# A change to a kernel

A Trainium2 kernel in raw Bass. Each change is traced through the code before it is run; then its result is given, and at the end why.

## The inputs

From the reference program:

~~~python
kernel_name = 'mk_rec_standalone_d1_rec_r8_6b59be'
_drawn_inputs = setup_inputs
def setup_inputs(seed: int=0):
    np.random.seed(seed)
    _w = jnp.asarray
    def _rec_inputs():
        import jax
        import jax.numpy as jnp
        _rk = jax.random.key(seed)
        r_user = jax.random.randint(jax.random.fold_in(_rk, 1), (2048,), 72, 499949, jnp.int32)
        r_item = jax.random.randint(jax.random.fold_in(_rk, 2), (2048,), 13, 99986, jnp.int32)
        return (r_user, r_item)
    r_user, r_item = _rec_inputs()
    def _L0_rec_setup():
        import jax, jax.numpy as jnp
        import numpy as np
        B = 2048
        USER_NUM = 62500
        ITEM_NUM = 12500
        D = 512
        DEEP = [512, 256, 128, 64]
        key = jax.random.key(seed)
        ks = jax.random.split(key, 12)
        s = 0.02
        inp = {'user': jax.random.randint(ks[0], (B,), 0, USER_NUM, dtype=jnp.int64 if jax.config.jax_enable_x64 else jnp.int32), 'item': jax.random.randint(ks[1], (B,), 0, ITEM_NUM, dtype=jnp.int64 if jax.config.jax_enable_x64 else jnp.int32), 'user_emb': jax.random.normal(ks[2], (USER_NUM, D // 2), dtype=jnp.float32) * s, 'item_emb': jax.random.normal(ks[3], (ITEM_NUM, D // 2), dtype=jnp.float32) * s, 'cw1': jax.random.normal(ks[4], (D,), dtype=jnp.float32) * s, 'cw2': jax.random.normal(ks[5], (D,), dtype=jnp.float32) * s, 'dW1': jax.random.normal(ks[6], (DEEP[0], DEEP[1]), dtype=jnp.float32) * s, 'db1': jnp.zeros((DEEP[1],), dtype=jnp.float32), 'dW2': jax.random.normal(ks[7], (DEEP[1], DEEP[2]), dtype=jnp.float32) * s, 'db2': jnp.zeros((DEEP[2],), dtype=jnp.float32), 'dW3': jax.random.normal(ks[8], (DEEP[2], DEEP[3]), dtype=jnp.float32) * s, 'db3': jnp.zeros((DEEP[3],), dtype=jnp.float32), 'Wo': jax.random.normal(ks[9], (D + DEEP[3], 1), dtype=jnp.float32) * s, 'bo': jnp.zeros((1,), dtype=jnp.float32)}
        return inp
    _L0_rec_all = _L0_rec_setup()
    _L0_rec_in = {k: v for k, v in _L0_rec_all.items() if k in ('user_emb', 'item_emb', 'cw1', 'cw2', 'dW1', 'db1', 'dW2', 'db2', 'dW3', 'db3', 'Wo', 'bo')}
    del _L0_rec_all
    return {'r_user': r_user, 'r_item': r_item, 'L0_rec_user_emb': _L0_rec_in['user_emb'], 'L0_rec_item_emb': _L0_rec_in['item_emb'], 'L0_rec_cw1': _L0_rec_in['cw1'], 'L0_rec_cw2': _L0_rec_in['cw2'], 'L0_rec_dW1': _L0_rec_in['dW1'], 'L0_rec_db1': _L0_rec_in['db1'], 'L0_rec_dW2': _L0_rec_in['dW2'], 'L0_rec_db2': _L0_rec_in['db2'], 'L0_rec_dW3': _L0_rec_in['dW3'], 'L0_rec_db3': _L0_rec_in['db3'], 'L0_rec_Wo': _L0_rec_in['Wo'], 'L0_rec_bo': _L0_rec_in['bo']}
def setup_inputs(seed=0):
    import zlib
    import numpy as np
    out = dict(_drawn_inputs(seed))
    spreads = {'L0_rec_db1': (0.0, 0.1), 'L0_rec_db2': (0.0, 0.1), 'L0_rec_db3': (0.0, 0.1)}
    factors = {'L0_rec_cw1': 27.056, 'L0_rec_cw2': 5.045, 'L0_rec_dW1': 8.0, 'L0_rec_dW2': 8.0}
    for name, (base, spread) in spreads.items():
        noise = np.random.default_rng([zlib.crc32(name.encode()), seed]).standard_normal(out[name].shape)
        drawn = base * np.exp(spread * noise) if base else spread * noise
        out[name] = jnp.asarray(drawn.astype(out[name].dtype))
    for name, factor in factors.items():
        out[name] = (out[name] * factor).astype(out[name].dtype)
    return out
~~~

## The kernel

This version passes the check below. Lines that stand in the diff are not repeated here, as marked.

~~~python
from contextlib import ExitStack
import concourse.bass as bass
from concourse import mybir
P = 128
def recommender(nc, user_ids, item_ids, user_emb, item_emb, cw1, cw2,
                dW1, db1, dW2, db2, dW3, db3, Wo, bo, scores):
    f32, f32r, i32 = mybir.dt.float32, mybir.dt.float32r, mybir.dt.int32
    ALU, ACT = mybir.AluOpType, mybir.ActivationFunctionType
    BATCH = user_ids.shape[0]
    HALF = user_emb.shape[1]
# ... lines 11 to 42 stand in the diff
        w2 = sb("w2", [P, C2, H2])
        w2_hi = sb("w2_hi", [P, C2, H2], f32r)
        w2_lo = sb("w2_lo", [P, C2, H2], f32r)
        w3 = sb("w3", [P, H3])
        R_DOT, R_B1, R_B2, R_B3, R_WOH = 0, DOTS * C1, DOTS * C1 + C2, DOTS * C1 + C2 + 1, DOTS * C1 + C2 + 2
        ROWS = R_WOH + 1
        vec_rows = sb("vec_rows", [P, P])
        vec = sb("vec", [P, ROWS])
        neg_b1 = sb("neg_b1", [P, C2])
# ... lines 52 to 101 stand in the diff
            sp.dma_start(vec_rows[R_B2:R_B3, :], row(db2)).then_inc(vec_landed, 16)
            sp.dma_start(vec_rows[R_DOT:R_DOT + C1, :], row(cw1)).then_inc(vec_landed, 16)
            sp.dma_start(vec_rows[R_DOT + C1:R_DOT + 2 * C1, :], row(cw2)).then_inc(vec_landed, 16)
# ... lines 105 to 112 stand in the diff
            sp.dma_start(scores.rearrange("(p t) -> p t", t=TILES), score[:, :]).then_inc(stored, 16)
            sp.wait_ge(stored, 16)
        @block.gpsimd
        def _(pool):
            pool.memset(ident[:, :], 0.0).then_inc(ident_zeroed, 1)
# ... lines 118 to 272 stand in the diff
            def vectors_to_columns():
                pe.wait_ge(vec_landed, 16 * 7)
                nc.tensor.transpose(h2p[:, 0:P], vec_rows[:, :], ident[:, :]).then_inc(vecT_done, 1)
            def fold_b1():
# ... lines 277 to 398 stand in the diff
def kernel(**inputs):
    import numpy as np
    import concourse.bacc as bacc
    from concourse.bass_utils import run_bass_kernel_spmd
    nc = bacc.Bacc("TRN2", target_bir_lowering=False, num_devices=1)
    arrays = {name: np.ascontiguousarray(inputs[name]) for name in INPUTS}
    args = [nc.dram_tensor(name, a.shape, mybir.dt.from_np(a.dtype), kind="ExternalInput").ap()
            for name, a in arrays.items()]
    batch = arrays["r_user"].shape[0]
    scores = nc.dram_tensor("scores", (batch,), mybir.dt.float32, kind="ExternalOutput").ap()
    recommender(nc, *args, scores)
    ran = run_bass_kernel_spmd(nc, [arrays], core_ids=[0])
    return ran.results[0]["scores"]
~~~

## The check

Each version is built for the chip and then run in the instruction-level simulator with its race detector on. The run must end, and the outputs must be finite and agree with the reference within bounds. A version can fail by a data race, a semaphore race, a deadlock, NaN or inf, wrong values, a read of memory that it has not written, or a refusal by the build. The simulator fills memory that was never written with NaN and refuses most reads of bytes that still belong to an earlier tile.

## Change 1, to the kernel above

~~~diff
--- before.py
+++ after.py
@@ -11,32 +11,39 @@
     D = 2 * HALF
     H1, H2, H3 = dW1.shape[1], dW2.shape[1], dW3.shape[1]
     TILES = BATCH // P
-    S = 2
-    N = S * P
-    BLOCKS = TILES // S
     CH = HALF // P
     C1 = D // P
     C2 = H1 // P
-    UNITS = 2 * BLOCKS
     TABLES = (user_emb, item_emb)
     DOTS = 3
+    Q = 32
+    BANK = 512
     WARM_UP = 14
-    Q = 32
+    SIZE = [2] + [4] * ((TILES - 4) // 4) + [2]
+    BLOCKS = len(SIZE)
+    FIRST = [sum(SIZE[:b]) for b in range(BLOCKS)]
+    LAST = BLOCKS - 1
+    def rows_of(b):
+        return SIZE[b] * P
+    def pieces(b, table):
+        per_table = SIZE[b] // 2
+        before = sum(SIZE[:b]) + table * per_table
+        return list(range(before, before + per_table))
     with ExitStack() as ctx:
         def sb(name, shape, dt=f32):
             return ctx.enter_context(nc.sbuf_tensor(name, shape, dt))
         def psum(name):
-            return ctx.enter_context(nc.psum_tensor(name, [P, 512], f32))
+            return ctx.enter_context(nc.psum_tensor(name, [P, BANK], f32))
         def sem(name):
             return ctx.enter_context(nc.semaphore(name))
         ids = sb("ids", [P, 2, TILES], i32)
         wrap = sb("wrap", [P, 2, TILES])
         wrapped = sb("wrapped", [P, 2, TILES])
         row_ids = sb("row_ids", [P, 2, TILES], i32)
-        x = sb("x", [P, UNITS, S, HALF])
-        xT = sb("xT", [P, UNITS, CH, N])
-        xT_hi = sb("xT_hi", [P, UNITS, CH, N], f32r)
-        xT_lo = sb("xT_lo", [P, UNITS, CH, N], f32r)
+        x = sb("x", [P, 2, TILES, HALF])
+        xT = sb("xT", [P, TILES * C1 * P])
+        xT_hi = sb("xT_hi", [P, TILES * C1 * P], f32r)
+        xT_lo = sb("xT_lo", [P, TILES * C1 * P], f32r)
         w1 = sb("w1", [P, C1, H1])
         w1_hi = sb("w1_hi", [P, C1, H1], f32r)
         w1_lo = sb("w1_lo", [P, C1, H1], f32r)
@@ -52,50 +59,57 @@
         b2_folded = sb("b2_folded", [P, 1])
         bo_all = sb("bo_all", [P, 1])
         dot_w = sb("dot_w", [P, C1, Q])
-        woh = sb("woh", [P, Q])
+        woh = sb("woh", [P, 2, 4])
+        pairs = sb("pairs", [P, 2, 4])
+        pick = sb("pick", [P, 4])
         ident = sb("ident", [P, P])
-        h1_hi = sb("h1_hi", [P, 2, C2, N], f32r)
-        h1_lo = sb("h1_lo", [P, 2, C2, N], f32r)
-        h2 = sb("h2", [P, 2, N])
-        h3 = sb("h3", [P, 2, N])
-        dots = sb("dots", [P, 2, P])
-        parts = sb("parts", [P, BLOCKS, S, 2, 4])
-        both = sb("both", [P, TILES, 4])
+        h1_hi = sb("h1_hi", [P, 2, C2, BANK], f32r)
+        h1_lo = sb("h1_lo", [P, 2, C2, BANK], f32r)
+        h2 = sb("h2", [P, 2, BANK])
+        h3 = sb("h3", [P, 2, BANK // 2])
+        dots = sb("dots", [P, 2, BANK])
+        rows = sb("rows", [P, TILES, 4])
         cross2 = sb("cross2", [P, TILES])
         cross = sb("cross", [P, TILES])
         score = sb("score", [P, TILES])
         tp = [psum("tp0"), psum("tp1")]
-        h1p = [[psum(f"h1p{buf}{n}") for n in range(C2)] for buf in range(2)]
-        h23_bank, dot_bank = psum("h23_bank"), psum("dot_bank")
-        h2p, h3p = h23_bank[:, 0:N], h23_bank[:, N:N + P]
-        last_part = h23_bank[:, N + P:N + P + S]
-        dotp, dotTp = dot_bank[:, 0:P], dot_bank[:, P:2 * P]
-        def dot_regions(b):
-            return (tp[0][:, 0:P], tp[0][:, P:2 * P]) if b == BLOCKS - 1 else (dotp, dotTp)
+        h1p = [psum("h1p0"), psum("h1p1"), psum("h1p2")]
+        h2p, dotp, mixed = psum("h2p"), psum("dotp"), psum("mixed")
+        h3p = mixed[:, 0:BANK // 2]
+        foldp = mixed[:, BANK - 1:BANK]
+        last_part = tp[1][:, 0:2]
+        def rowsp(b):
+            return tp[0][:, 0:4 * SIZE[b]] if b == LAST else mixed[:, BANK // 2:BANK // 2 + 4 * SIZE[b]]
+        def of_piece(tile, k):
+            return tile[:, k * BANK:(k + 1) * BANK]
+        def chunk(tile, b, c):
+            start = FIRST[b] * C1 * P + c * rows_of(b)
+            return tile[:, start:start + rows_of(b)]
         ids_landed = [sem("user_ids_landed"), sem("item_ids_landed")]
-        vec_landed, w1_landed = sem("vec_landed"), sem("w1_landed")
+        vec_landed = sem("vec_landed")
+        w1_landed = [sem("w1_user_landed"), sem("w1_item_landed")]
         w2_landed, w3_landed, bo_landed = sem("w2_landed"), sem("w3_landed"), sem("bo_landed")
-        x_landed = [sem(f"x_landed{k}") for k in range(UNITS)]
+        x_landed = [[sem(f"x{table}_{t}_landed") for t in range(TILES)] for table in range(2)]
         wrap_done, ids_ready = sem("wrap_done"), sem("ids_ready")
-        vec_zeroed = sem("vec_zeroed")
-        zeroed, ident_zeroed, ident_ready = sem("zeroed"), sem("ident_zeroed"), sem("ident_ready")
+        vec_zeroed, zeroed = sem("vec_zeroed"), sem("zeroed")
+        ident_zeroed, ident_ready = sem("ident_zeroed"), sem("ident_ready")
+        pairs_ready, pick_ready = sem("pairs_ready"), sem("pick_ready")
         vecT_done, vec_ready, cols_ready = sem("vecT_done"), sem("vec_ready"), sem("cols_ready")
         fold_done, b2_ready = sem("fold_done"), sem("b2_ready")
         w1_hi_ready, w1_lo_ready = sem("w1_hi_ready"), sem("w1_lo_ready")
         w2_hi_ready, w2_lo_ready = sem("w2_hi_ready"), sem("w2_lo_ready")
         xT_done, hi_ready, whole_ready, lo_ready = sem("xT_done"), sem("hi_ready"), sem("whole_ready"), sem("lo_ready")
         h1_done, h1_hi_ready, h1_lo_ready = sem("h1_done"), sem("h1_hi_ready"), sem("h1_lo_ready")
-        h2_done, h2_ready, h3_done = sem("h2_done"), sem("h2_ready"), sem("h3_done")
-        h3a_ready, h3b_ready = sem("h3a_ready"), sem("h3b_ready")
-        dots_done, dots_ready, dotsT_done, parts_ready = sem("dots_done"), sem("dots_ready"), sem("dotsT_done"), sem("parts_ready")
-        both_ready, cross2_ready, cross_ready, score_ready = sem("both_ready"), sem("cross2_ready"), sem("cross_ready"), sem("score_ready")
-        last_dots_done, last_part_done, stored = sem("last_dots_done"), sem("last_part_done"), sem("stored")
+        h2_done, h2_ready, h3_done, h3_ready = sem("h2_done"), sem("h2_ready"), sem("h3_done"), sem("h3_ready")
+        dots_done, dots_ready = sem("dots_done"), sem("dots_ready")
+        rows_done, rows_kept = sem("rows_done"), sem("rows_kept")
+        cross2_ready, cross_ready, score_ready = sem("cross2_ready"), sem("cross_ready"), sem("score_ready")
+        last_part_done, stored = sem("last_part_done"), sem("stored")
         block = ctx.enter_context(nc.Block())
         @block.sync
         def _(sp):
             sp.dma_start(ids[:, 0, :], user_ids.rearrange("(p t) -> p t", t=TILES)).then_inc(ids_landed[0], 16)
-            sp.dma_start(ids[:, 1, :], item_ids.rearrange("(p t) -> p t", t=TILES)).then_inc(ids_landed[1], 16)
-            sp.dma_start(w1[:, :, :], dW1.rearrange("(c p) n -> p c n", p=P)).then_inc(w1_landed, 16)
+            sp.dma_start(w1[:, 0:CH, :], dW1[0:HALF, :].rearrange("(c p) n -> p c n", p=P)).then_inc(w1_landed[0], 16)
             row = lambda v: v.rearrange("(r n) -> r n", n=P)
             sp.wait_ge(vec_zeroed, 1)
             sp.dma_start(vec_rows[R_B1:R_B2, :], row(db1)).then_inc(vec_landed, 16)
@@ -105,8 +119,8 @@
             sp.dma_start(vec_rows[R_DOT + 2 * C1:R_B1, :], Wo[0:D, :].rearrange("(r n) o -> r (n o)", n=P)).then_inc(vec_landed, 16)
             sp.dma_start(vec_rows[R_B3:R_WOH, :].rearrange("a (r n) -> a r n", n=H3),
                          db3.rearrange("(a r n) -> a r n", a=1, r=1).to_broadcast([1, P // H3, H3])).then_inc(vec_landed, 16)
-            sp.dma_start(vec_rows[R_WOH:ROWS, 0:H3], Wo[D:D + H3, :].rearrange("(r n) o -> r (n o)", n=H3)).then_inc(vec_landed, 16)
-            sp.dma_start(w2[:, :, :], dW2.rearrange("(c p) n -> p c n", p=P)).then_inc(w2_landed, 16)
+            sp.dma_start(vec_rows[R_WOH:ROWS, :].rearrange("a (r n) -> a r n", n=H3),
+                         Wo[D:D + H3, :].rearrange("(a r n) o -> a r (n o)", a=1, r=1).to_broadcast([1, P // H3, H3])).then_inc(vec_landed, 16)
             sp.dma_start(w3[:, :], dW3).then_inc(w3_landed, 16)
             sp.dma_start(bo_all[:, :], bo.rearrange("(a n) -> a n", a=1).to_broadcast([P, 1])).then_inc(bo_landed, 16)
             sp.wait_ge(score_ready, 2)
@@ -118,155 +132,155 @@
             pool.wait_ge(ident_zeroed, 1)
             pool.affine_select(out=ident[:, :], in_=ident[:, :], compare_op=ALU.not_equal, fill=1.0,
                                base=0, pattern=[[-1, P]], channel_multiplier=1).then_inc(ident_ready, 1)
-            for k in range(UNITS):
-                if k < 2:
-                    pool.wait_ge(ids_ready, k + 1)
-                for s in range(S):
-                    t = (k // 2) * S + s
-                    pool.indirect_dma_start(
-                        out=x[:, k, s, :], out_offset=None, in_=TABLES[k % 2],
-                        in_offset=bass.IndirectOffsetOnAxis(ap=row_ids[:, k % 2, t:t + 1], axis=0),
-                    ).then_inc(x_landed[k], 16)
+            for b in range(BLOCKS):
+                for table in range(2):
+                    if b == 0:
+                        pool.wait_ge(ids_ready, table + 1)
+                    for t in range(FIRST[b], FIRST[b] + SIZE[b]):
+                        pool.indirect_dma_start(
+                            out=x[:, table, t, :], out_offset=None, in_=TABLES[table],
+                            in_offset=bass.IndirectOffsetOnAxis(ap=row_ids[:, table, t:t + 1], axis=0),
+                        ).then_inc(x_landed[table][t], 16)
         @block.scalar
         def _(act):
+            act.dma_start(ids[:, 1, :], item_ids.rearrange("(p t) -> p t", t=TILES)).then_inc(ids_landed[1], 16)
+            act.dma_start(w1[:, CH:C1, :], dW1[HALF:D, :].rearrange("(c p) n -> p c n", p=P)).then_inc(w1_landed[1], 16)
+            act.dma_start(w2[:, :, :], dW2.rearrange("(c p) n -> p c n", p=P)).then_inc(w2_landed, 16)
             act.preload_act_table(ACT.Relu)
-            act.wait_ge(w1_landed, 16)
-            nc.scalar.activation(w1_hi[:, :, :], w1[:, :, :], ACT.Copy).then_inc(w1_hi_ready, 1)
-            def hi_of(k):
-                act.wait_ge(xT_done, k + 1)
-                nc.scalar.activation(xT_hi[:, k, :, :], tp[k % 2][:, :], ACT.Copy).then_inc(hi_ready, 1)
-            def whole_of(k):
-                act.wait_ge(lo_ready, k + 1)
-                nc.scalar.activation(xT[:, k, :, :], tp[k % 2][:, :], ACT.Copy).then_inc(whole_ready, 1)
+            def hi_of(b, table):
+                for k in pieces(b, table):
+                    act.wait_ge(xT_done, k + 1)
+                    nc.scalar.activation(of_piece(xT_hi, k), tp[k % 2][:, :], ACT.Copy).then_inc(hi_ready, 1)
+            def whole_of(b, table):
+                for k in pieces(b, table):
+                    act.wait_ge(lo_ready, k + 1)
+                    nc.scalar.activation(of_piece(xT, k), tp[k % 2][:, :], ACT.Copy).then_inc(whole_ready, 1)
+            def keep_dots(b):
+                act.wait_ge(dots_done, b + 1)
+                if b >= 2:
+                    act.wait_ge(rows_done, b - 1)
+                nc.scalar.activation(dots[:, b % 2, 0:rows_of(b)], dotp[:, 0:rows_of(b)], ACT.Copy).then_inc(dots_ready, 1)
             def keep_h2(b):
                 act.wait_ge(h2_done, b + 1)
                 if b == 0:
                     act.wait_ge(b2_ready, 1)
                 if b >= 2:
                     act.wait_ge(h3_done, b - 1)
-                nc.scalar.activation(h2[:, b % 2, :], h2p[:, 0:N], ACT.Relu, bias=b2_folded[:, 0:1]).then_inc(h2_ready, 1)
-            def keep_h3_first(b):
+                nc.scalar.activation(h2[:, b % 2, 0:rows_of(b)], h2p[:, 0:rows_of(b)], ACT.Relu,
+                                     bias=b2_folded[:, 0:1]).then_inc(h2_ready, 1)
+            def keep_h3(b):
                 act.wait_ge(h3_done, b + 1)
-                if b == 0:
-                    act.wait_ge(zeroed, 4)
-                if b >= 2:
-                    act.wait_ge(dots_done, b - 1)
-                nc.scalar.activation(h3[0:H3, b % 2, 0:P], h3p[0:H3, 0:P], ACT.Relu,
-                                     bias=vec[0:H3, R_B3:R_B3 + 1]).then_inc(h3a_ready, 1)
-            def keep_dots(b):
-                if b == BLOCKS - 1:
-                    act.wait_ge(last_dots_done, 1)
-                else:
-                    act.wait_ge(dots_done, b + 1)
-                if b >= 2:
-                    act.wait_ge(dotsT_done, b - 1)
-                nc.scalar.activation(dots[:, b % 2, :], dot_regions(b)[0], ACT.Copy).then_inc(dots_ready, 1)
-            hi_of(0)
+                if b >= 2:
+                    act.wait_ge(rows_done, b - 1)
+                nc.scalar.activation(h3[:, b % 2, 0:rows_of(b) // 2], h3p[:, 0:rows_of(b) // 2], ACT.Relu,
+                                     bias=vec[:, R_B3:R_B3 + 1]).then_inc(h3_ready, 1)
+            for table in range(2):
+                act.wait_ge(w1_landed[table], 16)
+                nc.scalar.activation(w1_hi[:, table * CH:(table + 1) * CH, :], w1[:, table * CH:(table + 1) * CH, :],
+                                     ACT.Copy).then_inc(w1_hi_ready, 1)
             act.wait_ge(w2_landed, 16)
             nc.scalar.activation(w2_hi[:, :, :], w2[:, :, :], ACT.Copy).then_inc(w2_hi_ready, 1)
-            whole_of(0)
+            act.wait_ge(vec_ready, 1)
+            hi_of(0, 0)
+            whole_of(0, 0)
             for b in range(BLOCKS):
-                if b >= 2:
-                    keep_dots(b - 2)
-                hi_of(2 * b + 1)
+                hi_of(b, 1)
+                whole_of(b, 1)
                 if b >= 1:
+                    keep_dots(b - 1)
                     keep_h2(b - 1)
-                whole_of(2 * b + 1)
-                if b + 1 < BLOCKS:
-                    hi_of(2 * b + 2)
+                if b < LAST:
+                    hi_of(b + 1, 0)
+                    whole_of(b + 1, 0)
                 if b >= 1:
-                    keep_h3_first(b - 1)
-                if b + 1 < BLOCKS:
-                    whole_of(2 * b + 2)
-            keep_dots(BLOCKS - 2)
-            keep_dots(BLOCKS - 1)
-            keep_h2(BLOCKS - 1)
-            keep_h3_first(BLOCKS - 1)
+                    keep_h3(b - 1)
+            keep_dots(LAST)
+            keep_h2(LAST)
+            keep_h3(LAST)
         @block.vector
         def _(dve):
             nc.vector.memset(vec_rows[:, :], 0.0).then_inc(vec_zeroed, 1)
             nc.vector.memset(dot_w[:, :, :], 0.0).then_inc(zeroed, 1)
-            nc.vector.memset(woh[:, :], 0.0).then_inc(zeroed, 1)
-            for buf in range(2):
-                nc.vector.memset(h3[H3:P, buf, :], 0.0).then_inc(zeroed, 1)
+            nc.vector.memset(woh[:, :, :], 0.0).then_inc(zeroed, 1)
             for table in range(2):
-                rows = TABLES[table].shape[0]
+                count = TABLES[table].shape[0]
                 dve.wait_ge(ids_landed[table], 16)
-                nc.vector.tensor_scalar(wrap[:, table, :], ids[:, table, :], 0.0, float(rows),
+                nc.vector.tensor_scalar(wrap[:, table, :], ids[:, table, :], 0.0, float(count),
                                         ALU.is_lt, ALU.mult).then_inc(wrap_done, 1)
                 dve.wait_ge(wrap_done, 2 * table + 1)
                 nc.vector.tensor_tensor(wrapped[:, table, :], wrap[:, table, :], ids[:, table, :], ALU.add).then_inc(wrap_done, 1)
                 dve.wait_ge(wrap_done, 2 * table + 2)
-                nc.vector.tensor_scalar(row_ids[:, table, :], wrapped[:, table, :], 0.0, float(rows - 1),
+                nc.vector.tensor_scalar(row_ids[:, table, :], wrapped[:, table, :], 0.0, float(count - 1),
                                         ALU.max, ALU.min).then_inc(ids_ready, 1)
+            dve.wait_ge(ident_ready, 1)
+            blocks_of_ident = ident[:, :].rearrange("p (c q) -> p c q", q=Q)
+            nc.vector.tensor_tensor(pairs[:, :, :], blocks_of_ident[:, 0:2, 0:4], blocks_of_ident[:, 2:4, 0:4], ALU.add).then_inc(pairs_ready, 1)
+            dve.wait_ge(pairs_ready, 1)
+            nc.vector.tensor_tensor(pick[:, :], pairs[:, 0, :], pairs[:, 1, :], ALU.add).then_inc(pick_ready, 1)
             def lo_of(k):
                 dve.wait_ge(hi_ready, k + 1)
-                nc.vector.tensor_tensor(xT_lo[:, k, :, :], tp[k % 2][:, :].rearrange("p (c n) -> p c n", c=CH),
-                                        xT_hi[:, k, :, :].bitcast(f32), ALU.subtract).then_inc(lo_ready, 1)
-            dve.wait_ge(w1_hi_ready, 1)
-            nc.vector.tensor_tensor(w1_lo[:, :, :], w1[:, :, :], w1_hi[:, :, :].bitcast(f32), ALU.subtract).then_inc(w1_lo_ready, 1)
+                nc.vector.tensor_tensor(of_piece(xT_lo, k), tp[k % 2][:, :], of_piece(xT_hi, k).bitcast(f32),
+                                        ALU.subtract).then_inc(lo_ready, 1)
+            def lo_of_table(b, table):
+                for k in pieces(b, table):
+                    lo_of(k)
+            for table in range(2):
+                dve.wait_ge(w1_hi_ready, table + 1)
+                nc.vector.tensor_tensor(w1_lo[:, table * CH:(table + 1) * CH, :], w1[:, table * CH:(table + 1) * CH, :],
+                                        w1_hi[:, table * CH:(table + 1) * CH, :].bitcast(f32), ALU.subtract).then_inc(w1_lo_ready, 1)
+            dve.wait_ge(w2_hi_ready, 1)
+            nc.vector.tensor_tensor(w2_lo[:, :, :], w2[:, :, :], w2_hi[:, :, :].bitcast(f32), ALU.subtract).then_inc(w2_lo_ready, 1)
             dve.wait_ge(vecT_done, 1)
             nc.vector.tensor_copy(vec[:, :], h2p[:, 0:ROWS]).then_inc(vec_ready, 1)
             dve.wait_ge(vec_ready, 1)
-            dve.wait_ge(zeroed, 4)
+            dve.wait_ge(zeroed, 2)
+            nc.vector.tensor_scalar(neg_b1[:, :], vec[:, R_B1:R_B2], -1.0, None, ALU.mult).then_inc(cols_ready, 1)
             nc.vector.tensor_copy(dot_w[:, :, 0:DOTS],
                                   vec[:, R_DOT:R_B1].rearrange("p (i c) -> p c i", c=C1)).then_inc(cols_ready, 1)
-            nc.vector.tensor_copy(woh[:, DOTS:DOTS + 1], vec[:, R_WOH:ROWS]).then_inc(cols_ready, 1)
-            nc.vector.tensor_scalar(neg_b1[:, :], vec[:, R_B1:R_B2], -1.0, None, ALU.mult).then_inc(cols_ready, 1)
-            dve.wait_ge(cols_ready, 3)
-            lo_of(0)
-            dve.wait_ge(w2_hi_ready, 1)
-            nc.vector.tensor_tensor(w2_lo[:, :, :], w2[:, :, :], w2_hi[:, :, :].bitcast(f32), ALU.subtract).then_inc(w2_lo_ready, 1)
-            def keep_h1(b):
-                for n in range(C2):
-                    dve.wait_ge(h1_done, C2 * b + n + 1)
-                    if b >= 2:
-                        dve.wait_ge(h2_done, b - 1)
-                    nc.vector.tensor_scalar(h1_hi[:, b % 2, n, :], h1p[b % 2][n][:, 0:N], neg_b1[:, n:n + 1], None,
-                                            ALU.max).then_inc(h1_hi_ready, 1)
-                    dve.wait_ge(h1_hi_ready, C2 * b + n + 1)
-                    nc.vector.scalar_tensor_tensor(h1_lo[:, b % 2, n, :], h1p[b % 2][n][:, 0:N], neg_b1[:, n:n + 1],
-                                                   h1_hi[:, b % 2, n, :].bitcast(f32),
-                                                   ALU.max, ALU.subtract).then_inc(h1_lo_ready, 1)
-            def keep_h3_second(b):
-                dve.wait_ge(h3_done, b + 1)
-                if b >= 2:
-                    dve.wait_ge(dots_done, b - 1)
-                nc.vector.tensor_scalar(h3[0:H3, b % 2, P:N], h3p[H3:P, 0:P], vec[H3:P, R_B3:R_B3 + 1], 0.0,
-                                        ALU.add, ALU.max).then_inc(h3b_ready, 1)
-            def keep_parts(b):
-                dve.wait_ge(dotsT_done, b + 1)
-                nc.vector.tensor_copy(parts[:, b, :, :, :],
-                                      dot_regions(b)[1].rearrange("p (s h q) -> p s h q", s=S, h=2)[:, :, :, 0:4]).then_inc(parts_ready, 1)
-            lo_of(1)
+            for half in range(2):
+                nc.vector.tensor_copy(woh[half * H3:(half + 1) * H3, half, DOTS:DOTS + 1],
+                                      vec[half * H3:(half + 1) * H3, R_WOH:ROWS]).then_inc(cols_ready, 1)
+            dve.wait_ge(cols_ready, 4)
+            lo_of_table(0, 0)
             dve.wait_ge(fold_done, 1)
-            nc.vector.tensor_tensor(b2_folded[:, :], h3p[:, 0:1], vec[:, R_B2:R_B3], ALU.add).then_inc(b2_ready, 1)
+            nc.vector.tensor_tensor(b2_folded[:, :], foldp, vec[:, R_B2:R_B3], ALU.add).then_inc(b2_ready, 1)
+            def keep_h1_hi(b, n):
+                dve.wait_ge(h1_done, C2 * b + n + 1)
+                if b >= 2:
+                    dve.wait_ge(h2_done, b - 1)
+                nc.vector.tensor_scalar(h1_hi[:, b % 2, n, 0:rows_of(b)], h1p[(C2 * b + n) % 3][:, 0:rows_of(b)],
+                                        neg_b1[:, n:n + 1], None, ALU.max).then_inc(h1_hi_ready, 1)
+            def keep_h1_lo(b, n):
+                dve.wait_ge(h1_hi_ready, C2 * b + n + 1)
+                nc.vector.scalar_tensor_tensor(h1_lo[:, b % 2, n, 0:rows_of(b)], h1p[(C2 * b + n) % 3][:, 0:rows_of(b)],
+                                               neg_b1[:, n:n + 1], h1_hi[:, b % 2, n, 0:rows_of(b)].bitcast(f32),
+                                               ALU.max, ALU.subtract).then_inc(h1_lo_ready, 1)
+            def keep_rows(b):
+                dve.wait_ge(rows_done, b + 1)
+                nc.vector.tensor_copy(rows[:, FIRST[b]:FIRST[b] + SIZE[b], :],
+                                      rowsp(b).rearrange("p (t i) -> p t i", i=4)).then_inc(rows_kept, 1)
             for b in range(BLOCKS):
                 if b >= 2:
-                    keep_parts(b - 2)
-                if b >= 1:
-                    lo_of(2 * b + 1)
-                if b >= 1:
-                    keep_h3_second(b - 1)
-                if b + 1 < BLOCKS:
-                    lo_of(2 * b + 2)
-                keep_h1(b)
-            keep_parts(BLOCKS - 2)
-            keep_parts(BLOCKS - 1)
-            dve.wait_ge(parts_ready, BLOCKS)
-            of_tile = parts[:, :, :, :, :].rearrange("p b s h i -> p (b s) h i")
-            nc.vector.tensor_tensor(both[:, :, :], of_tile[:, :, 0, :], of_tile[:, :, 1, :], ALU.add).then_inc(both_ready, 1)
-            dve.wait_ge(both_ready, 1)
-            nc.vector.scalar_tensor_tensor(cross2[:, :], both[:, :, 1], 1.0, both[:, :, 2], ALU.add, ALU.mult).then_inc(cross2_ready, 1)
-            keep_h3_second(BLOCKS - 1)
+                    keep_rows(b - 2)
+                lo_of_table(b, 1)
+                keep_h1_hi(b, 0)
+                keep_h1_lo(b, 0)
+                keep_h1_hi(b, 1)
+                if b < LAST:
+                    lo_of_table(b + 1, 0)
+                keep_h1_lo(b, 1)
+            keep_rows(LAST - 1)
+            keep_rows(LAST)
+            dve.wait_ge(rows_kept, BLOCKS)
+            nc.vector.scalar_tensor_tensor(cross2[:, :], rows[:, :, 1], 1.0, rows[:, :, 2], ALU.add, ALU.mult).then_inc(cross2_ready, 1)
             dve.wait_ge(cross2_ready, 1)
-            nc.vector.scalar_tensor_tensor(cross[:, :], both[:, :, 0], 1.0, cross2[:, :], ALU.add, ALU.mult).then_inc(cross_ready, 1)
+            nc.vector.scalar_tensor_tensor(cross[:, :], rows[:, :, 0], 1.0, cross2[:, :], ALU.add, ALU.mult).then_inc(cross_ready, 1)
             dve.wait_ge(cross_ready, 1)
             dve.wait_ge(bo_landed, 16)
-            nc.vector.scalar_tensor_tensor(score[:, :], both[:, :, 3], bo_all[:, 0:1], cross[:, :], ALU.add, ALU.add).then_inc(score_ready, 1)
+            nc.vector.scalar_tensor_tensor(score[:, :], rows[:, :, 3], bo_all[:, 0:1], cross[:, :], ALU.add, ALU.add).then_inc(score_ready, 1)
             dve.wait_ge(last_part_done, 1)
             dve.wait_ge(score_ready, 1)
-            nc.vector.tensor_tensor(score[:, TILES - S:TILES], score[:, TILES - S:TILES], last_part, ALU.add).then_inc(score_ready, 1)
+            nc.vector.tensor_tensor(score[:, FIRST[LAST]:TILES], score[:, FIRST[LAST]:TILES], last_part, ALU.add).then_inc(score_ready, 1)
         @block.tensor
         def _(pe):
             mm = nc.tensor.matmul
@@ -277,122 +291,128 @@
                 pe.wait_ge(vec_ready, 1)
                 pe.wait_ge(w2_landed, 16)
                 for c in range(C2):
-                    last = mm(h3p, w2[:, c, :], vec[:, R_B1 + c:R_B1 + c + 1].to_broadcast([P, P]), start=(c == 0), stop=(c == C2 - 1))
+                    last = mm(foldp, w2[:, c, :], vec[:, R_B1 + c:R_B1 + c + 1], start=(c == 0), stop=(c == C2 - 1))
                 last.then_inc(fold_done, 1)
-            def transpose_unit(k):
-                pe.wait_ge(x_landed[k], 16 * S)
-                if k >= 2:
-                    pe.wait_ge(whole_ready, k - 1)
-                for s in range(S):
-                    for c in range(CH):
-                        last = nc.tensor.transpose(tp[k % 2][:, c * N + s * P:c * N + (s + 1) * P],
-                                                   x[:, k, s, c * P:(c + 1) * P], ident[:, :])
-                last.then_inc(xT_done, 1)
+            def transpose_table(b, table):
+                N = rows_of(b)
+                for k in pieces(b, table):
+                    if k >= 2:
+                        pe.wait_ge(whole_ready, k - 1)
+                    chunks = range(CH) if SIZE[b] == 2 else [k - pieces(b, table)[0]]
+                    for s in range(SIZE[b]):
+                        if k == pieces(b, table)[0]:
+                            pe.wait_ge(x_landed[table][FIRST[b] + s], 16)
+                        for place, c in enumerate(chunks):
+                            last = nc.tensor.transpose(tp[k % 2][:, place * N + s * P:place * N + (s + 1) * P],
+                                                       x[:, table, FIRST[b] + s, c * P:(c + 1) * P], ident[:, :])
+                    last.then_inc(xT_done, 1)
             def layer1_half(b, table):
-                k = 2 * b + table
-                pe.wait_ge(hi_ready, k + 1)
+                hi_of_chunk = [pieces(b, table)[0 if SIZE[b] == 2 else c] + 1 for c in range(CH)]
+                if b == 0:
+                    pe.wait_ge(w1_lo_ready, table + 1)
                 for n in range(C2):
-                    if table == 0 and n == C2 - 1 and b == 0:
-                        transpose_unit(1)
-                    if table == 0 and b >= 2:
-                        pe.wait_ge(h1_lo_ready, C2 * (b - 2) + n + 1)
+                    g = C2 * b + n
+                    if table == 0 and g >= 3:
+                        pe.wait_ge(h1_lo_ready, g - 2)
                     cols = slice(n * P, (n + 1) * P)
-                    out = h1p[b % 2][n][:, 0:N]
+                    out = h1p[g % 3][:, 0:rows_of(b)]
                     for c in range(CH):
                         wc = table * CH + c
-                        mm(out, w1_hi[:, wc, cols], xT_hi[:, k, c, :], start=(wc == 0), stop=False)
-                        mm(out, w1_lo[:, wc, cols], xT_hi[:, k, c, :], start=False, stop=False)
-                    pe.wait_ge(lo_ready, k + 1)
+                        if n == 0:
+                            pe.wait_ge(hi_ready, hi_of_chunk[c])
+                        mm(out, w1_hi[:, wc, cols], chunk(xT_hi, b, wc), start=(wc == 0), stop=False)
+                        mm(out, w1_lo[:, wc, cols], chunk(xT_hi, b, wc), start=False, stop=False)
                     for c in range(CH):
                         wc = table * CH + c
-                        last = mm(out, w1_hi[:, wc, cols], xT_lo[:, k, c, :], start=False, stop=(wc == C1 - 1))
+                        if n == 0:
+                            pe.wait_ge(lo_ready, hi_of_chunk[c])
+                        last = mm(out, w1_hi[:, wc, cols], chunk(xT_lo, b, wc), start=False, stop=(wc == C1 - 1))
                     if table == 1:
                         last.then_inc(h1_done, 1)
             def layer2_part(b, c):
-                if b == 0:
-                    pe.wait_ge(w2_lo_ready, 1)
-                    pe.wait_ge(b2_ready, 1)
-                else:
-                    pe.wait_ge(h3a_ready, b)
-                    pe.wait_ge(h3b_ready, b)
+                out = h2p[:, 0:rows_of(b)]
+                if c == 0:
+                    if b == 0:
+                        pe.wait_ge(w2_lo_ready, 1)
+                        pe.wait_ge(vec_ready, 1)
+                    else:
+                        pe.wait_ge(h2_ready, b)
                 pe.wait_ge(h1_hi_ready, C2 * b + c + 1)
-                mm(h2p, w2_hi[:, c, :], h1_hi[:, b % 2, c, :], start=(c == 0), stop=False)
-                mm(h2p, w2_lo[:, c, :], h1_hi[:, b % 2, c, :], start=False, stop=False)
+                mm(out, w2_hi[:, c, :], h1_hi[:, b % 2, c, 0:rows_of(b)], start=(c == 0), stop=False)
+                mm(out, w2_lo[:, c, :], h1_hi[:, b % 2, c, 0:rows_of(b)], start=False, stop=False)
                 pe.wait_ge(h1_lo_ready, C2 * b + c + 1)
-                last = mm(h2p, w2_hi[:, c, :], h1_lo[:, b % 2, c, :], start=False, stop=(c == C2 - 1))
+                last = mm(out, w2_hi[:, c, :], h1_lo[:, b % 2, c, 0:rows_of(b)], start=False, stop=(c == C2 - 1))
                 if c == C2 - 1:
                     last.then_inc(h2_done, 1)
             def dot_products(b):
                 if b == 0:
-                    pe.wait_ge(cols_ready, 3)
-                elif b < BLOCKS - 1:
-                    pe.wait_ge(parts_ready, b)
-                pe.wait_ge(whole_ready, 2 * b + 2)
-                for c in range(CH):
-                    for s in range(S):
-                        for table in range(2):
-                            q = Q * (2 * s + table)
-                            last = mm(dot_regions(b)[0][q:q + Q, :], dot_w[:, table * CH + c, :],
-                                      xT[:, 2 * b + table, c, s * P:(s + 1) * P],
-                                      start=(c == 0), stop=(c == CH - 1 and (table == 1 or b == BLOCKS - 1)))
-                if b == BLOCKS - 1:
-                    last.then_inc(last_dots_done, 1)
+                    pe.wait_ge(cols_ready, 4)
+                else:
+                    pe.wait_ge(dots_ready, b)
+                pe.wait_ge(whole_ready, pieces(b, 1)[-1] + 1)
+                for c in range(C1):
+                    last = mm(dotp[c * Q:(c + 1) * Q, 0:rows_of(b)], dot_w[:, c, :], chunk(xT, b, c), start=True, stop=True)
+                last.then_inc(dots_done, 1)
             def layer3(b):
                 if b == 0:
                     pe.wait_ge(w3_landed, 16)
+                if b >= 2:
+                    pe.wait_ge(rows_kept, b - 1 if b < LAST else b)
                 pe.wait_ge(h2_ready, b + 1)
-                for s in range(S):
-                    last = mm(h3p[s * H3:(s + 1) * H3, 0:P], w3[:, :], h2[:, b % 2, s * P:(s + 1) * P], start=True, stop=True)
+                N = rows_of(b) // 2
+                for half in range(2):
+                    last = mm(h3p[half * H3:(half + 1) * H3, 0:N], w3[:, :], h2[:, b % 2, half * N:(half + 1) * N], start=True, stop=True)
                 last.then_inc(h3_done, 1)
-            def last_dot(b):
-                pe.wait_ge(h3a_ready, b + 1)
-                pe.wait_ge(h3b_ready, b + 1)
-                for s in range(S):
-                    q = Q * 2 * s
-                    last = mm(dotp[q:q + Q, 0:P], woh[:, :], h3[:, b % 2, s * P:(s + 1) * P], start=False, stop=True)
-                last.then_inc(dots_done, 1)
             def dots_to_rows(b):
+                if b == 0:
+                    pe.wait_ge(pick_ready, 1)
                 pe.wait_ge(dots_ready, b + 1)
-                nc.tensor.transpose(dot_regions(b)[1], dots[:, b % 2, :], ident[:, :]).then_inc(dotsT_done, 1)
+                if b < LAST:
+                    pe.wait_ge(h3_ready, b + 1)
+                for s in range(SIZE[b]):
+                    last = mm(rowsp(b)[:, 4 * s:4 * s + 4], dots[:, b % 2, s * P:(s + 1) * P], pick[:, :],
+                              start=(s == 0), stop=(b == LAST and s == SIZE[b] - 1))
+                if b == LAST:
+                    last.then_inc(rows_done, 1)
+            def h3_to_rows(b):
+                of_half = rowsp(b).rearrange("p (h s i) -> p h s i", h=2, i=4)
+                for s in range(SIZE[b] // 2):
+                    last = mm(of_half[:, :, s, :], h3[:, b % 2, s * P:(s + 1) * P], woh[:, :, :], start=False, stop=(s == SIZE[b] // 2 - 1))
+                last.then_inc(rows_done, 1)
             def keep_warm(n):
                 for _ in range(n):
-                    mm(dotp, ident[:, :], ident[:, :], start=True, stop=True)
+                    mm(dotp[:, 0:P], ident[:, :], ident[:, :], start=True, stop=True)
             pe.wait_ge(ident_ready, 1)
             keep_warm(WARM_UP)
             vectors_to_columns()
-            transpose_unit(0)
+            transpose_table(0, 0)
             keep_warm(2)
-            pe.wait_ge(w1_lo_ready, 1)
             for b in range(BLOCKS):
                 layer1_half(b, 0)
+                if b == 0:
+                    fold_b1()
                 if b >= 2:
                     dots_to_rows(b - 2)
-                if b == 0:
-                    fold_b1()
-                else:
-                    transpose_unit(2 * b + 1)
+                    h3_to_rows(b - 2)
+                transpose_table(b, 1)
+                if b >= 1:
+                    dot_products(b - 1)
                     for c in range(C2):
                         layer2_part(b - 1, c)
-                    dot_products(b - 1)
-                if b + 1 < BLOCKS:
-                    transpose_unit(2 * b + 2)
+                layer1_half(b, 1)
+                if b < LAST:
+                    transpose_table(b + 1, 0)
                 if b >= 1:
                     layer3(b - 1)
-                layer1_half(b, 1)
-                if 1 <= b < BLOCKS - 1:
-                    last_dot(b - 1)
-            last_dot(BLOCKS - 2)
-            layer2_part(BLOCKS - 1, 0)
-            dot_products(BLOCKS - 1)
-            layer2_part(BLOCKS - 1, 1)
-            dots_to_rows(BLOCKS - 2)
-            dots_to_rows(BLOCKS - 1)
-            layer3(BLOCKS - 1)
-            pe.wait_ge(h3a_ready, BLOCKS)
-            pe.wait_ge(h3b_ready, BLOCKS)
-            for s in range(S):
-                last = mm(last_part[:, s:s + 1], h3[:, (BLOCKS - 1) % 2, s * P:(s + 1) * P], woh[:, DOTS:DOTS + 1], start=True, stop=True)
-            last.then_inc(last_part_done, 1)
+            layer2_part(LAST, 0)
+            dot_products(LAST)
+            layer2_part(LAST, 1)
+            dots_to_rows(LAST - 1)
+            h3_to_rows(LAST - 1)
+            dots_to_rows(LAST)
+            layer3(LAST)
+            pe.wait_ge(h3_ready, BLOCKS)
+            mm(last_part, h3[:, LAST % 2, 0:P], woh[:, :, DOTS], start=True, stop=True).then_inc(last_part_done, 1)
 INPUTS = ["r_user", "r_item", "L0_rec_user_emb", "L0_rec_item_emb", "L0_rec_cw1", "L0_rec_cw2",
           "L0_rec_dW1", "L0_rec_db1", "L0_rec_dW2", "L0_rec_db2", "L0_rec_dW3", "L0_rec_db3",
           "L0_rec_Wo", "L0_rec_bo"]
~~~

### Trace

1. The diff, hunk by hunk.
 - Constants: `S`, `N`, `UNITS` go; `SIZE`, `FIRST`, `LAST`, `rows_of`, `pieces` come. `x`, `xT`, `xT_hi`, `xT_lo` become flat.
 - Buffers: `woh` is [P,2,4]; `pairs` and `pick` are new; `h1_*`, `h2`, `dots` grow; `rows` replaces `parts`/`both`.
 - PSUM: two `tp`, three `h1p`, `h2p`, `dotp`, `mixed`. `mixed` holds `h3p`, `rowsp` and `foldp`.
 - Semaphores: `x_landed` per tile and table, `w1_landed` split, `rows_done`, `rows_kept`, `pick_ready`.
 - SP and ACT DMAs: item ids, half of `w1` and `w2` move to ACT; the `Wo` tail is repeated to 128 entries.
 - Gather, ACT, DVE and PE loops are rewritten over unequal blocks.

2. Sizes. TILES=16, CH=2, C1=4, C2=2. `SIZE`=[2,4,4,4,2], `FIRST`=[0,2,6,10,14], LAST=4. `pieces`: block 0 has [0],[1]; block 1 has [2,3],[4,5]; block 2 has [6,7],[8,9]; block 3 has [10,11],[12,13]; block 4 has [14],[15]. Sixteen pieces of 512 make 8192 columns, exactly `TILES * C1 * P`. `chunk(.,1,c)` starts at 1024+512c, which is piece 2+c; `chunk(.,0,c)` starts at 256c, two chunks per piece. In `transpose_table`, a size-4 piece holds one chunk with N=512 and a size-2 piece holds two with N=256. The layouts agree.

3. Space. PSUM takes 2+3+3 = 8 banks of 2 KiB, all that exist. SBUF grows by about 13 KiB: 8 for `h1_*`, 2 for `h2`, 3 for `dots`. The four large x buffers are 128 KiB as before, and the rest is near 45 KiB, well under 208 KiB.

4. Setup. `vec_landed` gets db1, db2, cw1, cw2, Wo head, db3 and Wo tail: seven, matching `16 * 7`. Row `R_WOH` is now full, so `vec[half * H3:...]` holds the tail weights in both halves. `cols_ready` gets `neg_b1`, `dot_w` and two `woh` copies: 4, as waited. `zeroed` gets two memsets, as waited. `pick[p,i]` sums ident columns 32c+i, so it is 1 at p=32c+i; its reads follow `ident_ready` and `pairs_ready`, with inputs starting on partition 0.

5. Does startup deadlock, since ACT now waits for `vec_ready` before `hi_of(0, 0)`? DVE reaches `vec` after `w1_hi_ready` 2 and `w2_hi_ready` 1, both issued earlier on ACT. PE issues `vectors_to_columns()` before `transpose_table(0, 0)`. `fold_b1` follows `layer1_half(0, 0)`, which needs lo piece 0, and DVE does that before `fold_done`. No cycle.

6. `tp` ring. Piece k waits `whole_ready` k-1, so piece k-2 has been copied whole. Each whole waits lo, each lo waits hi, so ACT and DVE never read one bank together. Piece 3, in iteration 0, needs whole 1; ACT does `whole_of(0, 1)` before `hi_of(1, 0)`. Pieces 6 and 7 need wholes 4 and 5, which ACT does before `keep_dots(0)`. The chain closes.

7. `h1p` ring, g=2b+n, bank g%3. g=3 waits `h1_lo_ready` 1 (g=0); g=5 waits 3 (g=2). Could PE wait for a lo queued behind its own later work? For g=5, DVE runs `keep_h1_lo(1, 0)` after `h1_done` 3, given by `layer1_half(1, 1)`, issued before `layer1_half(2, 0)`. Last, g=9 waits 7, produced from block 3. For `layer2_part(0, 1)` DVE runs lo pieces 2 and 3 before `keep_h1_lo(0, 1)`, and those were transposed in iteration 0. `h1_hi` reuse waits `h2_done` b-1. No cycle or overwrite.

8. `dotp`, `dots`, `h2`, `h3`. `dot_products(b)` waits `dots_ready` b; `layer2_part(b, 0)` waits `h2_ready` b, so the previous read has ended. `keep_dots`, `keep_h3` (via `rows_done` b-1) and `keep_h2` (via `h3_done` b-1) guard the double buffers. Each quadrant c of `dotp` is written by its own 32-row product, so `dots` is read fully written, with zero in rows 3 to 31 of each quadrant.

9. `mixed`, the shared bank. DVE's `foldp` read gives `b2_ready`; `keep_h2(0)` waits for it, and `layer3(0)` waits `h2_ready` 1. `dots_to_rows(0)` waits `h3_ready` 1, so ACT has left the bank. Then `layer3(1)` follows `h3_to_rows(0)` in iteration 2. Does it wait for `keep_rows(0)`? `if b >= 2:` skips it, and `layer3(2)` waits only `rows_kept` 1 although `keep_rows(1)` is due. The Trainium skill's PSUM page guards by bank and quadrant, so disjoint columns would not excuse this.

10. Following that suspicion. In iteration b DVE issues `keep_rows(b - 2)` and only then `lo_of_table(b, 1)`. PE's `layer1_half(b, 1)` waits `lo_ready` for those pieces before `layer3(b - 1)`: 9 and 10 for b=2, 13 and 14 for b=3, 16 for b=4. The Trainium skill's VectorE page says a following op does not start until the pipe empties, and its PSUM page calls the VectorE queue strict FIFO. This is an earlier PSUM read finishing before a later op's increment, not the read-after-write hazard that VectorE page warns of. So `layer3(1..3)` are ordered after `keep_rows(0..2)`. After the loop no such lo exists, and `layer3(LAST)` waits `rows_kept` 4 explicitly. The same orders keep `keep_h3(b)` and `keep_rows` apart, since each lies behind a PE step that waits for the other.

11. Written bits in `mixed`. `dots_to_rows` starts at s=0, clearing the bank's bits; s=1..3 find their columns clear and overwrite. `h3_to_rows` then adds with bits set. `layer3` starts come before or after the pair, never between; `h3p` was already copied. Only the last matmul carries stop, leaving some columns without their own; the PSUM page says `last_mm` has no observable effect.

12. Values. `layer3` puts half h of the rows at partitions 64h; `of_half[:, :, s, :]` selects tiles s and s+SIZE/2, and `woh[:, h, 3]` is nonzero only in half h. That gives each tile its own deep term, in column 3, where the dots contribute zero. Output and moving operand are both [128,2,4].

13. The tail. `rowsp(4)` is in `tp[0]` and `last_part` in `tp[1]`; `dot_products(4)` waited `whole_ready` 16, so both banks are free. `rows_done` 5 comes from `dots_to_rows(4)`. `h3` buffer 0 is rewritten after `rows_done` 3. `last_part` [128,2] is added to score columns 14 and 15. ACT's `keep_dots(4)` needs only `rows_done` 3, already given, so the tail ends.

14. Weighing. No counted fault remains. The riskiest new access is `layer3(1)` writing `mixed` beside `keep_rows(0)`; it is closed by `pe.wait_ge(lo_ready, hi_of_chunk[c])` on a later DVE op. Residual doubt lies in the partial stop flags and in how the detector credits that FIFO order. The forecast is a pass.

Verdict before the run: it passes the check (chance of passing: 82 in 100).

### Result

The version passed the check. It also gave the right result on a Trainium2 chip.

## Why change 1 passed

A near version failed with a data race:

~~~text
PsumBankConflict: PSUM bank conflict (core 0): DVE READ(tp0) and the earlier Activation READ(tp0) both use PSUM bank 0, partitions 0-31, and nothing orders them: the earlier instruction is Activation instruction #8 and engine DVE is only synchronized with Activation instructions through #7.
Prior Instruction I-187 : ACT Activation out=[dt.float32@xT_set:[[8192, 128], [1, 512]]] in=[dt.float32@tp0_set:[[512, 128], [1, 512]], 0, 1, 0] func=ActivationFunctionType.Copy  update:S[whole_ready]++1
[cut]
~~~

From that version to this one (the hunks that bear on the fault; 4 others are left out):

~~~diff
--- before.py
+++ after.py
@@ -153,4 +154,5 @@
             def whole_of(b, table):
                 for k in pieces(b, table):
+                    act.wait_ge(lo_ready, k + 1)
                     nc.scalar.activation(of_piece(xT, k), tp[k % 2][:, :], ACT.Copy).then_inc(whole_ready, 1)
             def keep_dots(b):
@@ -296,5 +298,4 @@
                 for k in pieces(b, table):
                     if k >= 2:
-                        pe.wait_ge(lo_ready, k - 1)
                         pe.wait_ge(whole_ready, k - 1)
                     chunks = range(CH) if SIZE[b] == 2 else [k - pieces(b, table)[0]]
~~~

The easiest break is in the `tp` banks, where ACT and DVE both read the same transposed piece. `hi_of` copies it, `lo_of` on DVE subtracts after `hi_ready`, and `whole_of` copies it again on ACT. `act.wait_ge(lo_ready, k + 1)` in `whole_of` holds the second ACT read back until DVE has finished with that piece. The kernel before the change had the same wait.

The near version lacked that line. PE instead waited for both `lo_ready` and `whole_ready` before refilling the bank. This protected the overwrite but left the two reads of one piece unordered. Its message names a DVE read of tp0 and an ACT read of tp0 that updates `whole_ready`. The message as cut does not show the DVE instruction; it is likely `lo_of`, which waits only for `hi_ready`. The other DVE reader of tp0 in the printed code, `keep_rows(LAST)`, comes only at the end. DVE was synchronized only through Activation instruction #7, and the copy is #8.

The deciding rule is in the message, and the Trainium skill's PSUM page agrees: two engines on one bank and quadrant collide, a ScalarE read against a VectorE read included. With the wait in `whole_of`, `whole_ready` already implies `lo_ready`, so PE's separate `lo_ready` wait could go.

The trace in hindsight. The forecast was right. Step 6 decided it: "Each whole waits lo, each lo waits hi" is the order that the near version lacked.

Step 1 is false in saying that `x` is among those that "become flat": `x` is [P, 2, TILES, HALF].
Step 10 is incomplete in "a following op does not start until the pipe empties": the VectorE page adds that a next op that is not held starts earlier. Strict FIFO and the later op's increment remain as its support.
Step 13 is false in "needs only `rows_done` 3": `keep_dots(4)` also waits `dots_done` 5, given by `dot_products(LAST)`.

The passing run settles that the partial stop flags and the DVE order were accepted by the checker; the chip run also gave the right result.

To carry over. When two engines read one PSUM bank in turn, check that each later read waits for the other engine's read of the same piece; a wait before the bank is refilled does not order the two reads.
